# A change to a kernel

A Trainium2 kernel in Tile for eight cores. Each change is traced through the code before it is run; then its result is given, and at the end why.

## The inputs

From the reference program:

~~~python
kernel_name = 'mk_prb_d1_jaxref_r4_7df91a'
_drawn_inputs = setup_float32
def setup_float32(seed: int=0):
    np.random.seed(seed)
    _w = jnp.asarray
    def _L0_attn_setup():
        import math
        import jax, jax.numpy as jnp
        import numpy as np
        IN_F, OUT_F, HID = (1024, 1024, 1024)
        WINDOW, STRIPES = (6, 3)
        def make_sparse_mask(n_in=IN_F, n_out=OUT_F, window=WINDOW, stripes=STRIPES):
            m = np.zeros((n_in, n_out), dtype=np.float32)
            stride = int(math.sqrt(n_in))
            for k in range(stripes):
                ps = stride * k
                for i in range(0, n_in, window):
                    m[ps + i:ps + i + window, i:i + window] = 1.0
            mb = m.astype(bool)
            return jnp.asarray((mb | mb.T).astype(np.float32))
        key = jax.random.key(0)
        k1, k2, k3, k4 = jax.random.split(key, 4)
        scale = 1.0 / math.sqrt(IN_F)
        x = jax.random.normal(k1, (8, 192, IN_F), dtype=jnp.float32)
        w1 = jax.random.normal(k2, (HID, IN_F), dtype=jnp.float32) * scale
        w2 = jax.random.normal(k3, (OUT_F, HID), dtype=jnp.float32) * scale
        b2 = jax.random.normal(k4, (OUT_F,), dtype=jnp.float32) * scale
        return {'x': x, 'w1': w1, 'w2': w2, 'b2': b2, 'sparse_mask': make_sparse_mask()}
    _L0_attn_in = _L0_attn_setup()
    def _L0_ffn_setup():
        import jax, jax.numpy as jnp
        import numpy as np
        E4M3_MAX = 448.0
        E5M2_MAX = 57344.0
        EPS = 1e-12
        IN_FEATURES = 1024
        OUT_FEATURES = 1024
        BATCH, SEQ = (1, 512)
        def _amax_to_scale(amax, fp8_max):
            return fp8_max / jnp.maximum(amax, EPS)
        def _to_fp8_saturated(t, fp8_max, fp8_dtype):
            return jnp.clip(t, -fp8_max, fp8_max).astype(fp8_dtype)
        key = jax.random.key(0)
        kx, kw, kb = jax.random.split(key, 3)
        x = jax.random.normal(kx, (BATCH, SEQ, IN_FEATURES), dtype=jnp.float32)
        weight = jax.random.normal(kw, (OUT_FEATURES, IN_FEATURES), dtype=jnp.float32) * 0.02
        bias = jax.random.normal(kb, (OUT_FEATURES,), dtype=jnp.float32) * 0.02
        return {'x': x, 'weight': weight, 'bias': bias}
    _L0_ffn_in = _L0_ffn_setup()
    _d = {'L0_attn_x': _L0_attn_in['x'], 'L0_attn_w1': _L0_attn_in['w1'], 'L0_attn_w2': _L0_attn_in['w2'], 'L0_attn_b2': _L0_attn_in['b2'], 'L0_attn_sparse_mask': _L0_attn_in['sparse_mask'], 'L0_ffn_weight': _L0_ffn_in['weight'], 'L0_ffn_bias': _L0_ffn_in['bias']}
    _x0 = _d['L0_attn_x']
    _d['L0_attn_x'] = jax.random.normal(jax.random.fold_in(jax.random.key(0), 1), (8, 512, 1024), dtype=_x0.dtype)
    del _x0
    return _d
def setup_float32(seed=0):
    import zlib
    import numpy as np
    out = dict(_drawn_inputs(seed))
    spreads = {}
    factors = {'L0_attn_b2': 4.58, 'L0_ffn_bias': 3.428}
    for name, (base, spread) in spreads.items():
        noise = np.random.default_rng([zlib.crc32(name.encode()), seed]).standard_normal(out[name].shape)
        drawn = base * np.exp(spread * noise) if base else spread * noise
        out[name] = jnp.asarray(drawn.astype(out[name].dtype))
    for name, factor in factors.items():
        out[name] = (out[name] * factor).astype(out[name].dtype)
    return out
def setup_inputs():
    return {k: jnp.asarray(v).astype(jnp.bfloat16) for k, v in setup_float32(0).items()}
~~~

## The kernel

This version passes the check below.

~~~python
from concourse import mybir
from concourse.libnrt import PhysicalAddress, get_dma_mask_from_physical, logical_to_physical_core_id
from concourse.masks import make_identity
F32 = mybir.dt.float32
BF = mybir.dt.bfloat16
ALU = mybir.AluOpType
ACT = mybir.ActivationFunctionType
AX = mybir.AxisListType
CORES = ("core_a", "core_b", "hbm")
C_X = float(2**21 + 1)
C_W = float(2**20 + 1)
def input_shard_spec():
    return {
        "L0_attn_x": (CORES, None, None),
        "L0_attn_w1": (None, "core_a"),
        "L0_attn_w2": (("core_b", "hbm"), None),
        "L0_attn_sparse_mask": ("core_a", ("core_b", "hbm")),
        "L0_ffn_weight": (CORES, None),
    }
def kernel(tc, ins, outs):
    nc = tc.nc
    x_d, w1_d, w2_d = ins["L0_attn_x"], ins["L0_attn_w1"], ins["L0_attn_w2"]
    b2_d, mask_d = ins["L0_attn_b2"], ins["L0_attn_sparse_mask"]
    fw_d, fb_d = ins["L0_ffn_weight"], ins["L0_ffn_bias"]
    out_d = outs[0]
    pieces = [(i, c * 512, 512) for i in range(4) for c in range(2)][:7] + [(3, 512, 256), (3, 768, 256)]
    with (
        tc.sbuf_pool(name="const", bufs=1) as cp,
        tc.sbuf_pool(name="work", bufs=2) as wp,
        tc.psum_pool(name="ptp", bufs=2) as ptp,
        tc.psum_pool(name="pacc", bufs=5) as pacc,
        tc.psum_pool(name="psm", bufs=1) as psm,
        tc.manual_schedule(),
    ):
        fw = cp.tile([128, 1024], BF, name="fw")
        x = [cp.tile([128, 1024], BF, name=f"x{i}") for i in range(4)]
        w2 = cp.tile([128, 2, 1024], BF, name="w2")
        w1 = [cp.tile([128, 2, 512], BF, name=f"w1_{k}") for k in range(4)]
        mask = cp.tile([128, 4, 256], BF, name="mask")
        b2 = cp.tile([1, 1024], BF, name="b2")
        fb = cp.tile([1, 1024], BF, name="fb")
        attn_mine = [cp.tile([128, 256], BF, name=f"attn_mine{i}") for i in range(4)]
        attn_all = [cp.tile([128, 8, 256], BF, name=f"attn_all{i}") for i in range(4)]
        wqT_mine = [cp.tile([128, 2, 128], BF, name=f"wqT_mine{i}") for i in range(4)]
        wqT_all = [cp.tile([128, 8, 2, 128], BF, name=f"wqT_all{i}") for i in range(4)]
        wm_mine = cp.tile([1, 1], F32, name="wm_mine")
        wm_all = cp.tile([1, 8, 1], F32, name="wm_all")
        xm_mine = cp.tile([1, 1], F32, name="xm_mine")
        xm_all = cp.tile([1, 8, 1], F32, name="xm_all")
        o = [cp.tile([128, n], BF, name=f"o{j}") for j, (_, _, n) in enumerate(pieces)]
        o_all = [cp.tile([128, 8, n], BF, name=f"o_all{j}") for j, (_, _, n) in enumerate(pieces)]
        w1v = w1_d[:, :].rearrange("(k p) s -> p k s", p=128)
        def load_x(i):
            nc.sync.dma_start(out=x[i][:], in_=x_d[0, i * 128 : (i + 1) * 128, :])
        nc.sync.dma_start(out=fw[:], in_=fw_d[:, :])
        nc.sync.dma_start(out=w2[:], in_=w2_d[:, :].rearrange("(a p) d -> p a d", p=128))
        load_x(0)
        load_x(1)
        for k in range(4):
            nc.sync.dma_start(out=w1[k][:], in_=w1v[:, 2 * k : 2 * k + 2, :])
        nc.sync.dma_start(out=mask[:], in_=mask_d[:, :].rearrange("(i p) t -> p i t", p=128))
        nc.sync.dma_start(out=b2[:], in_=b2_d[:].rearrange("(o t) -> o t", o=1))
        nc.sync.dma_start(out=fb[:], in_=fb_d[:].rearrange("(o t) -> o t", o=1))
        load_x(2)
        load_x(3)
        warm = cp.tile([128, 512], BF, name="warm")
        nc.vector.memset(warm[:], 0.0)
        dummy = cp.tile([128, 8], BF, name="dummy")
        nc.scalar.activation(out=dummy[:], in_=warm[:, 0:8], func=ACT.Gelu)
        ident = cp.tile([128, 128], F32, name="ident")
        identb = cp.tile([128, 128], BF, name="identb")
        make_identity(nc, ident[:])
        nc.vector.tensor_copy(out=identb[:], in_=ident[:])
        ones = cp.tile([1, 128], F32, name="ones")
        nc.vector.memset(ones[:], 1.0)
        onesb = cp.tile([1, 128], BF, name="onesb")
        nc.vector.memset(onesb[:], 1.0)
        eps = cp.tile([128, 1], F32, name="eps")
        nc.vector.memset(eps[:], 1e-5)
        mhalf = cp.tile([128, 1], F32, name="mhalf")
        nc.vector.memset(mhalf[:], -0.5)
        for r in range(8):
            p = pacc.tile([128, 512], F32, name="acc")
            nc.tensor.matmul(p[:], warm[:, 0:128], warm[:], start=True, stop=True)
        stats = cp.tile([128, 4, 2, 6], F32, name="stats")
        mv = [cp.tile([128, 2], F32, name=f"mv{i}") for i in range(4)]
        rstd = [cp.tile([128, 1], F32, name=f"rstd{i}") for i in range(4)]
        nmr = [cp.tile([128, 1], F32, name=f"nmr{i}") for i in range(4)]
        nm = [cp.tile([128, 1], F32, name=f"nm{i}") for i in range(4)]
        ss = [cp.tile([128, 1], F32, name=f"ss{i}") for i in range(4)]
        fbB = cp.tile([128, 1024], BF, name="fbB")
        xmx = cp.tile([128, 4, 2], F32, name="xmx")
        xmn = cp.tile([128, 4, 2], F32, name="xmn")
        xnT = [cp.tile([128, 8, 128], BF, name=f"xnT{i}") for i in range(4)]
        xqT = [cp.tile([128, 8, 128], BF, name=f"xqT{i}") for i in range(4)]
        def partition_max(col, dst):
            p = psm.tile([128, 128], F32, name="sm")
            nc.tensor.transpose(p[0:1, :], col, ident[:])
            nc.vector.tensor_reduce(out=dst, in_=p[0:1, :], axis=AX.X, op=ALU.max)
        def global_scale(all_, limit, name):
            m = cp.tile([1, 1], F32, name=name + "_m")
            nc.vector.tensor_reduce(out=m[:], in_=all_[:, :, 0], axis=AX.X, op=ALU.max)
            p = psm.tile([128, 128], F32, name="sm")
            nc.tensor.matmul(p[:, 0:1], ones[:], m[:], start=True, stop=True)
            sc = cp.tile([128, 2], F32, name=name + "_s")
            nc.vector.tensor_scalar(out=sc[:, 1:2], in0=p[:, 0:1], scalar1=1e-12, scalar2=1.0 / limit,
                                    op0=ALU.max, op1=ALU.mult)
            nc.vector.reciprocal(out=sc[:, 0:1], in_=sc[:, 1:2])
            return sc
        def rstd_ops(i):
            nc.gpsimd.tensor_tensor(out=rstd[i][:], in0=rstd[i][:], in1=mhalf[:], op=ALU.pow)
            nc.gpsimd.tensor_tensor(out=nmr[i][:], in0=nm[i][:], in1=rstd[i][:], op=ALU.mult)
        def bn(i):
            for h in range(2):
                nc.vector.bn_stats(out=stats[:, i, h, :], in_=x[i][:, h * 512 : (h + 1) * 512])
            nc.vector.bn_aggr(out=mv[i][:], in_=stats[:, i, :, :])
        def bn_end(i):
            nc.vector.tensor_scalar(out=rstd[i][:], in0=mv[i][:, 1:2], scalar1=eps[:], scalar2=None, op0=ALU.add)
            nc.vector.tensor_scalar(out=nm[i][:], in0=mv[i][:, 0:1], scalar1=-1.0, scalar2=None, op0=ALU.mult)
            rstd_ops(i)
        def act_mean(i):
            nc.scalar.activation(out=fbB[:], in_=x[i][:], func=ACT.Identity, scale=-1.0 / 1024.0, accum_out=nm[i][:])
        def act_var(i):
            nc.scalar.activation(out=fbB[:], in_=x[i][:], func=ACT.Square, bias=nm[i][:], accum_out=ss[i][:])
            nc.vector.tensor_scalar(out=rstd[i][:], in0=ss[i][:], scalar1=1.0 / 1024.0, scalar2=eps[:],
                                    op0=ALU.mult, op1=ALU.add)
            rstd_ops(i)
        def fold(i):
            f = {0: x[i], 1: x[i]}
            ops = (ALU.max, ALU.min)
            for n in (512, 256, 128):
                for j in range(2):
                    t = wp.tile([128, n], BF, name=f"f{n}", bufs=2)
                    nc.vector.tensor_tensor(out=t[:], in0=f[j][:, 0:n], in1=f[j][:, n : 2 * n], op=ops[j])
                    f[j] = t
            for j in range(2):
                nc.vector.tensor_reduce(out=xmx[:, i, j : j + 1], in_=f[j][:], axis=AX.X, op=ops[j])
        def fold_norm(i):
            nc.vector.tensor_scalar(out=xmn[:, i, :], in0=xmx[:, i, :], scalar1=nm[i][:],
                                    scalar2=rstd[i][:], op0=ALU.add, op1=ALU.mult)
        xn = {}
        def normalize(i):
            xn[i] = wp.tile([128, 1024], BF, name="q")
            nc.vector.tensor_scalar(out=xn[i][:], in0=x[i][:], scalar1=rstd[i][:], scalar2=nmr[i][:],
                                    op0=ALU.mult, op1=ALU.add)
        def transposes(src):
            p = ptp.tile([128, 8, 128], BF, name="tp")
            for k in range(8):
                nc.tensor.transpose(p[:, k, :], src[:, k * 128 : (k + 1) * 128], identb[:])
            return p
        def transpose8(src, dst):
            p = transposes(src)
            nc.scalar.copy(out=dst, in_=p[:])
        with tc.collective(
            replica_groups=[list(range(8))],
            shared_outs=[t[:] for t in attn_all + wqT_all + [wm_all, xm_all] + o_all],
            sems=10 + len(pieces),
        ) as cc:
            s_wm, s_xm = cc.sems[:2]
            s_attn, s_wq, s_o = cc.sems[2:6], cc.sems[6:10], cc.sems[10:]
            def bcast(dst, src, sem):
                inc = cc.remote_dma_broadcast_einops(dst, src, remote_sem=sem, repeat="R p f -> S p R f")
                cc.wait_inc(sem, inc, acquire=[dst])
            wcol = cp.tile([128, 1], F32, name="wcol")
            nc.vector.tensor_reduce(out=wcol[:], in_=fw[:], axis=AX.X, op=ALU.max, apply_absolute_value=True)
            partition_max(wcol[:], wm_mine[:])
            bcast(wm_all[:], wm_mine[:], s_wm)
            w2T = cp.tile([128, 8, 256], BF, name="w2T")
            for h in range(2):
                transpose8(w2[:, h, :], w2T[:, :, h * 128 : (h + 1) * 128])
            bn(0)
            bn_end(0)
            bn(1)
            bn_end(1)
            normalize(0)
            fold(0)
            normalize(1)
            fold(1)
            pa = [pacc.tile([128, 512], F32, name="acc") for i in range(4)]
            def attn_mm(i, k):
                nc.tensor.matmul(pa[i][:, 0:256], w1[k // 2][:, k % 2, i * 128 : (i + 1) * 128], w2T[:, k, :],
                                 start=(k == 0), stop=(k == 7))
            for k in range(6):
                for i in range(4):
                    attn_mm(i, k)
            for i in range(4):
                for k in range(6, 8):
                    attn_mm(i, k)
            act_mean(2)
            for i in range(4):
                nc.vector.tensor_tensor(out=attn_mine[i][:], in0=pa[i][:, 0:256], in1=mask[:, i, :], op=ALU.mult)
                bcast(attn_all[i][:], attn_mine[i][:], s_attn[i])
            transpose8(xn[0], xnT[0][:])
            ws = global_scale(wm_all, 448.0, "ws")
            wsc = cp.tile([128, 1], F32, name="wsc")
            nc.vector.tensor_scalar(out=wsc[:], in0=ws[:, 0:1], scalar1=C_W, scalar2=None, op0=ALU.mult)
            wt = wp.tile([128, 1024], F32, name="v")
            nc.scalar.activation(out=wt[:], in_=fw[:], func=ACT.Abs, scale=wsc[:])
            act_var(2)
            transpose8(xn[1], xnT[1][:])
            wv = wp.tile([128, 1024], F32, name="v")
            nc.vector.tensor_scalar(out=wv[:], in0=fw[:], scalar1=ws[:, 0:1], scalar2=None, op0=ALU.mult)
            wd = wp.tile([128, 1024], F32, name="d", bufs=1)
            nc.vector.scalar_tensor_tensor(out=wd[:], in0=wt[:], scalar=C_W * 2.0**-6, in1=wv[:], op0=ALU.max, op1=ALU.subtract)
            wq = cp.tile([128, 1024], BF, name="wq")
            nc.vector.scalar_tensor_tensor(out=wq[:], in0=wt[:], scalar=C_W * 2.0**-6, in1=wd[:], op0=ALU.max, op1=ALU.subtract)
            bn(3)
            bn_end(3)
            fold(2)
            fold(3)
            for i in range(4):
                fold_norm(i)
            xcol = cp.tile([128, 1], F32, name="xcol")
            nc.vector.tensor_reduce(out=xcol[:], in_=xmn[:], axis=AX.XY, op=ALU.max, apply_absolute_value=True)
            normalize(2)
            normalize(3)
            g = [cp.tile([128, 2, 512], BF, name=f"g{i}") for i in range(4)]
            xb = [cp.tile([128, 2, 512], F32, name=f"xb{i}") for i in range(4)]
            def y_start(i, c):
                p = pacc.tile([128, 512], F32, name="acc")
                nc.tensor.matmul(p[:], onesb[:], b2[:, c * 512 : (c + 1) * 512], start=True, stop=False)
                return p
            def y_piece(p, i, c, j):
                for a in range(2):
                    nc.tensor.matmul(p[:], xnT[i][:, 4 * a + j, :], attn_all[j][:, a * 4 + 2 * c : a * 4 + 2 * c + 2, :],
                                     start=False, stop=(j == 3 and a == 1))
            def y_end(p, i, c):
                nc.scalar.activation(out=g[i][:, c, :], in_=p[:], func=ACT.Gelu)
            def y(i):
                for c in range(2):
                    p = y_start(i, c)
                    for j in range(4):
                        y_piece(p, i, c, j)
                    y_end(p, i, c)
            py = {(i, c): y_start(i, c) for i in range(2) for c in range(2)}
            def y01(j):
                for i in range(2):
                    for c in range(2):
                        y_piece(py[i, c], i, c, j)
            y01(0)
            y01(1)
            ptw = transposes(wq)
            for m in range(4):
                nc.scalar.copy(out=wqT_mine[m][:], in_=ptw[:, 2 * m : 2 * m + 2, :])
                bcast(wqT_all[m][:].rearrange("p r k n -> p r (k n)"), wqT_mine[m][:].rearrange("p k n -> p (k n)"), s_wq[m])
            y01(2)
            partition_max(xcol[:], xm_mine[:])
            bcast(xm_all[:], xm_mine[:], s_xm)
            transpose8(xn[2], xnT[2][:])
            y01(3)
            for i in range(2):
                for c in range(2):
                    y_end(py[i, c], i, c)
            transpose8(xn[3], xnT[3][:])
            for c in range(2):
                p = pacc.tile([128, 512], F32, name="acc")
                nc.tensor.matmul(p[:], onesb[:], fb[:, c * 512 : (c + 1) * 512], start=True, stop=True)
                nc.scalar.copy(out=fbB[:, c * 512 : (c + 1) * 512], in_=p[:])
            for i in range(4):
                nc.gpsimd.tensor_tensor(out=xb[i][:].rearrange("p c n -> p (c n)"), in0=x[i][:], in1=fbB[:], op=ALU.add)
            y(2)
            xs = global_scale(xm_all, 57344.0, "xs")
            inv = cp.tile([128, 1], F32, name="inv")
            nc.vector.tensor_tensor(out=inv[:], in0=xs[:, 1:2], in1=ws[:, 1:2], op=ALU.mult)
            qa = cp.tile([128, 4], F32, name="qa")
            qb = cp.tile([128, 4], F32, name="qb")
            for i in range(4):
                nc.vector.tensor_scalar(out=qa[:, i : i + 1], in0=rstd[i][:], scalar1=xs[:, 0:1], scalar2=None, op0=ALU.mult)
                nc.vector.tensor_scalar(out=qb[:, i : i + 1], in0=nmr[i][:], scalar1=xs[:, 0:1], scalar2=None, op0=ALU.mult)
            v_, q_ = {}, {}
            def quant_v(i):
                v_[i] = wp.tile([128, 1024], F32, name="v")
                nc.scalar.activation(out=v_[i][:], in_=x[i][:], func=ACT.Identity,
                                     scale=qa[:, i : i + 1], bias=qb[:, i : i + 1])
            def quant(i):
                v = v_[i]
                d = wp.tile([128, 1024], F32, name="d", bufs=1)
                nc.vector.scalar_tensor_tensor(out=d[:], in0=v[:], scalar=C_X, in1=v[:], op0=ALU.mult, op1=ALU.subtract)
                q_[i] = wp.tile([128, 1024], BF, name="q")
                nc.vector.scalar_tensor_tensor(out=q_[i][:], in0=v[:], scalar=C_X, in1=d[:], op0=ALU.mult, op1=ALU.subtract)
            def residual(i):
                for c in range(2):
                    nc.vector.tensor_tensor(out=xb[i][:, c, :], in0=g[i][:, c, :], in1=xb[i][:, c, :], op=ALU.add)
            def ffn(j):
                i, n0, n = pieces[j]
                p = pacc.tile([128, 512], F32, name="acc")
                r0, rn = n0 // 128, n // 128
                for k in range(8):
                    nc.tensor.matmul(p[:, 0:n], xqT[i][:, k, :], wqT_all[k // 2][:, r0 : r0 + rn, k % 2, :],
                                     start=(k == 0), stop=(k == 7))
                nc.vector.scalar_tensor_tensor(out=o[j][:], in0=p[:, 0:n], scalar=inv[:],
                                               in1=xb[i][:].rearrange("p c n -> p (c n)")[:, n0 : n0 + n],
                                               op0=ALU.mult, op1=ALU.add)
            quant_v(0)
            quant_v(1)
            quant(0)
            transpose8(q_[0], xqT[0][:])
            quant(1)
            residual(0)
            quant_v(2)
            ffn(0)
            transpose8(q_[1], xqT[1][:])
            ffn(1)
            quant(2)
            quant_v(3)
            residual(1)
            ffn(2)
            transpose8(q_[2], xqT[2][:])
            ffn(3)
            quant(3)
            y(3)
            residual(2)
            ffn(4)
            transpose8(q_[3], xqT[3][:])
            ffn(5)
            residual(3)
            for j in range(6, len(pieces)):
                ffn(j)
            def store(j, lo, hi, src):
                i, n0, n = pieces[j]
                nc.sync.dma_start(
                    out=out_d[lo:hi, i * 128 : (i + 1) * 128, n0 : n0 + n].rearrange("r p n -> p r n"), in_=src)
            for arm in tc.SwitchCoreId([mybir.EngineType.Pool, mybir.EngineType.SP], n=512):
                rank = arm.logical % 8
                node = arm.node_id_4
                phys = [logical_to_physical_core_id(arm.logical - rank + d, node, trn_type="TRN2") for d in range(8)]
                masks = [get_dma_mask_from_physical(phys[d], phys[0]) for d in range(8)]
                root = PhysicalAddress.from_phys(phys[0])
                for j in range(len(pieces)):
                    if rank:
                        cc.remote_dma(o_all[j][:, rank, :], o[j][:], remote_sem=s_o[j], pid=root.pnc,
                                      routing_id=root.rid, dma_engine_mask=masks[rank])
                    else:
                        store(j, 0, 1, o[j][:].rearrange("p (r n) -> p r n", r=1))
                        cc.wait_inc(s_o[j], sum(m.bit_count() for m in masks[1:]), acquire=[o_all[j][:]])
                        store(j, 1, 8, o_all[j][:, 1:8, :])
~~~

## The check

Each version is built for the chip and then run in the instruction-level simulator with its race detector on. The run must end, and the outputs must be finite and agree with the reference within bounds. A version can fail by a data race, a semaphore race, a deadlock, NaN or inf, wrong values, a read of memory that it has not written, or a refusal by the build. The simulator fills memory that was never written with NaN and refuses most reads of bytes that still belong to an earlier tile. Tile gives a tile its slot at its first write; tiles of one tag take their slots in the order in which the code first writes them, while other ready work may be reordered; a deadlock over slots is found when the kernel is built.

## Change 1, to the kernel above

~~~diff
--- before.py
+++ after.py
@@ -1,4 +1,4 @@
-from concourse import mybir
+from concourse import bass, mybir
 from concourse.libnrt import PhysicalAddress, get_dma_mask_from_physical, logical_to_physical_core_id
 from concourse.masks import make_identity
 F32 = mybir.dt.float32
@@ -13,9 +13,7 @@
     return {
         "L0_attn_x": (CORES, None, None),
         "L0_attn_w1": (None, "core_a"),
-        "L0_attn_w2": (("core_b", "hbm"), None),
-        "L0_attn_sparse_mask": ("core_a", ("core_b", "hbm")),
-        "L0_ffn_weight": (CORES, None),
+        "L0_attn_sparse_mask": ("core_a", None),
     }
 def kernel(tc, ins, outs):
     nc = tc.nc
@@ -23,7 +21,8 @@
     b2_d, mask_d = ins["L0_attn_b2"], ins["L0_attn_sparse_mask"]
     fw_d, fb_d = ins["L0_ffn_weight"], ins["L0_ffn_bias"]
     out_d = outs[0]
-    pieces = [(i, c * 512, 512) for i in range(4) for c in range(2)][:7] + [(3, 512, 256), (3, 768, 256)]
+    pieces = [(0, 0, 512), (1, 0, 512), (0, 512, 512), (2, 0, 512), (1, 512, 512), (3, 0, 512), (2, 512, 512),
+              (3, 512, 256), (3, 768, 256)]
     with (
         tc.sbuf_pool(name="const", bufs=1) as cp,
         tc.sbuf_pool(name="work", bufs=2) as wp,
@@ -36,33 +35,40 @@
         x = [cp.tile([128, 1024], BF, name=f"x{i}") for i in range(4)]
         w2 = cp.tile([128, 2, 1024], BF, name="w2")
         w1 = [cp.tile([128, 2, 512], BF, name=f"w1_{k}") for k in range(4)]
-        mask = cp.tile([128, 4, 256], BF, name="mask")
+        mask = cp.tile([128, 4, 2, 128], BF, name="mask")
         b2 = cp.tile([1, 1024], BF, name="b2")
         fb = cp.tile([1, 1024], BF, name="fb")
-        attn_mine = [cp.tile([128, 256], BF, name=f"attn_mine{i}") for i in range(4)]
-        attn_all = [cp.tile([128, 8, 256], BF, name=f"attn_all{i}") for i in range(4)]
-        wqT_mine = [cp.tile([128, 2, 128], BF, name=f"wqT_mine{i}") for i in range(4)]
-        wqT_all = [cp.tile([128, 8, 2, 128], BF, name=f"wqT_all{i}") for i in range(4)]
+        CI = [(c, m) for c in range(2) for m in range(2)]
+        attn_mine = {cm: cp.tile([128, 2, 128], BF, name=f"attn_mine{cm[0]}{cm[1]}") for cm in CI}
+        attn_all = {cm: cp.tile([128, 8, 2, 128], BF, name=f"attn_all{cm[0]}{cm[1]}") for cm in CI}
+        wqT_mine = {cm: cp.tile([128, 4, 64], BF, name=f"wqT_mine{cm[0]}{cm[1]}") for cm in CI}
+        wqT_all = {cm: cp.tile([128, 8, 4, 64], BF, name=f"wqT_all{cm[0]}{cm[1]}") for cm in CI}
         wm_mine = cp.tile([1, 1], F32, name="wm_mine")
+        wm_copy = cp.tile([1, 1], F32, name="wm_copy")
         wm_all = cp.tile([1, 8, 1], F32, name="wm_all")
         xm_mine = cp.tile([1, 1], F32, name="xm_mine")
         xm_all = cp.tile([1, 8, 1], F32, name="xm_all")
         o = [cp.tile([128, n], BF, name=f"o{j}") for j, (_, _, n) in enumerate(pieces)]
-        o_all = [cp.tile([128, 8, n], BF, name=f"o_all{j}") for j, (_, _, n) in enumerate(pieces)]
+        o_all = [cp.tile([128, 7, n], BF, name=f"o_all{j}") for j, (_, _, n) in enumerate(pieces)]
+        pid = nc.sync.partition_id()
+        quarter = pid % 4
         w1v = w1_d[:, :].rearrange("(k p) s -> p k s", p=128)
-        def load_x(i):
+        maskv = mask_d[:, :].rearrange("(i p) t -> p i t", p=128)
+        for i in range(2):
             nc.sync.dma_start(out=x[i][:], in_=x_d[0, i * 128 : (i + 1) * 128, :])
-        nc.sync.dma_start(out=fw[:], in_=fw_d[:, :])
-        nc.sync.dma_start(out=w2[:], in_=w2_d[:, :].rearrange("(a p) d -> p a d", p=128))
-        load_x(0)
-        load_x(1)
+        for c in range(2):
+            nc.sync.dma_start(out=fw[c * 64 : (c + 1) * 64, :], in_=fw_d[bass.ds(pid * 64 + c * 512, 64), :])
+        nc.sync.dma_start(out=fb[:], in_=fb_d[:].rearrange("(o t) -> o t", o=1))
+        nc.sync.dma_start(out=b2[:], in_=b2_d[:].rearrange("(o t) -> o t", o=1))
+        for i in range(2, 4):
+            nc.sync.dma_start(out=x[i][:], in_=x_d[0, i * 128 : (i + 1) * 128, :])
+        for c in range(2):
+            nc.sync.dma_start(out=w2[:, c, :], in_=w2_d[bass.ds(quarter * 128 + c * 512, 128), :])
+        nc.sync.dma_start(out=wm_copy[:], in_=wm_mine[:])
         for k in range(4):
             nc.sync.dma_start(out=w1[k][:], in_=w1v[:, 2 * k : 2 * k + 2, :])
-        nc.sync.dma_start(out=mask[:], in_=mask_d[:, :].rearrange("(i p) t -> p i t", p=128))
-        nc.sync.dma_start(out=b2[:], in_=b2_d[:].rearrange("(o t) -> o t", o=1))
-        nc.sync.dma_start(out=fb[:], in_=fb_d[:].rearrange("(o t) -> o t", o=1))
-        load_x(2)
-        load_x(3)
+        for c in range(2):
+            nc.sync.dma_start(out=mask[:, :, c, :], in_=maskv[:, :, bass.ds(quarter * 128 + c * 512, 128)])
         warm = cp.tile([128, 512], BF, name="warm")
         nc.vector.memset(warm[:], 0.0)
         dummy = cp.tile([128, 8], BF, name="dummy")
@@ -79,28 +85,27 @@
         nc.vector.memset(eps[:], 1e-5)
         mhalf = cp.tile([128, 1], F32, name="mhalf")
         nc.vector.memset(mhalf[:], -0.5)
-        for r in range(8):
-            p = pacc.tile([128, 512], F32, name="acc")
-            nc.tensor.matmul(p[:], warm[:, 0:128], warm[:], start=True, stop=True)
+        def pe_warm(count):
+            p = psm.tile([128, 512], F32, name="sm")
+            for _ in range(count):
+                nc.tensor.matmul(p[:], warm[:, 0:128], warm[:], start=True, stop=True)
         stats = cp.tile([128, 4, 2, 6], F32, name="stats")
         mv = [cp.tile([128, 2], F32, name=f"mv{i}") for i in range(4)]
         rstd = [cp.tile([128, 1], F32, name=f"rstd{i}") for i in range(4)]
+        nm = [cp.tile([128, 1], F32, name=f"nm{i}") for i in range(4)]
         nmr = [cp.tile([128, 1], F32, name=f"nmr{i}") for i in range(4)]
-        nm = [cp.tile([128, 1], F32, name=f"nm{i}") for i in range(4)]
         ss = [cp.tile([128, 1], F32, name=f"ss{i}") for i in range(4)]
-        fbB = cp.tile([128, 1024], BF, name="fbB")
-        xmx = cp.tile([128, 4, 2], F32, name="xmx")
-        xmn = cp.tile([128, 4, 2], F32, name="xmn")
+        xmx = cp.tile([128, 4], F32, name="xmx")
         xnT = [cp.tile([128, 8, 128], BF, name=f"xnT{i}") for i in range(4)]
         xqT = [cp.tile([128, 8, 128], BF, name=f"xqT{i}") for i in range(4)]
         def partition_max(col, dst):
-            p = psm.tile([128, 128], F32, name="sm")
-            nc.tensor.transpose(p[0:1, :], col, ident[:])
-            nc.vector.tensor_reduce(out=dst, in_=p[0:1, :], axis=AX.X, op=ALU.max)
+            p = psm.tile([128, 512], F32, name="sm")
+            nc.tensor.transpose(p[0:1, 0:128], col, ident[:])
+            nc.vector.tensor_reduce(out=dst, in_=p[0:1, 0:128], axis=AX.X, op=ALU.max)
         def global_scale(all_, limit, name):
             m = cp.tile([1, 1], F32, name=name + "_m")
             nc.vector.tensor_reduce(out=m[:], in_=all_[:, :, 0], axis=AX.X, op=ALU.max)
-            p = psm.tile([128, 128], F32, name="sm")
+            p = psm.tile([128, 512], F32, name="sm")
             nc.tensor.matmul(p[:, 0:1], ones[:], m[:], start=True, stop=True)
             sc = cp.tile([128, 2], F32, name=name + "_s")
             nc.vector.tensor_scalar(out=sc[:, 1:2], in0=p[:, 0:1], scalar1=1e-12, scalar2=1.0 / limit,
@@ -114,35 +119,27 @@
             for h in range(2):
                 nc.vector.bn_stats(out=stats[:, i, h, :], in_=x[i][:, h * 512 : (h + 1) * 512])
             nc.vector.bn_aggr(out=mv[i][:], in_=stats[:, i, :, :])
-        def bn_end(i):
             nc.vector.tensor_scalar(out=rstd[i][:], in0=mv[i][:, 1:2], scalar1=eps[:], scalar2=None, op0=ALU.add)
             nc.vector.tensor_scalar(out=nm[i][:], in0=mv[i][:, 0:1], scalar1=-1.0, scalar2=None, op0=ALU.mult)
             rstd_ops(i)
-        def act_mean(i):
-            nc.scalar.activation(out=fbB[:], in_=x[i][:], func=ACT.Identity, scale=-1.0 / 1024.0, accum_out=nm[i][:])
-        def act_var(i):
-            nc.scalar.activation(out=fbB[:], in_=x[i][:], func=ACT.Square, bias=nm[i][:], accum_out=ss[i][:])
-            nc.vector.tensor_scalar(out=rstd[i][:], in0=ss[i][:], scalar1=1.0 / 1024.0, scalar2=eps[:],
+        def act_stats(i):
+            junk = wp.tile([128, 1024], BF, name="q")
+            nc.scalar.activation(out=junk[:], in_=x[i][:], func=ACT.Identity, scale=-1.0 / 1024.0, accum_out=nm[i][:])
+            nc.scalar.activation(out=junk[:], in_=x[i][:], func=ACT.Square, bias=nm[i][:], accum_out=ss[i][:])
+        def act_stats_end(i):
+            nc.gpsimd.tensor_scalar(out=rstd[i][:], in0=ss[i][:], scalar1=1.0 / 1024.0, scalar2=eps[:],
                                     op0=ALU.mult, op1=ALU.add)
             rstd_ops(i)
-        def fold(i):
-            f = {0: x[i], 1: x[i]}
-            ops = (ALU.max, ALU.min)
-            for n in (512, 256, 128):
-                for j in range(2):
-                    t = wp.tile([128, n], BF, name=f"f{n}", bufs=2)
-                    nc.vector.tensor_tensor(out=t[:], in0=f[j][:, 0:n], in1=f[j][:, n : 2 * n], op=ops[j])
-                    f[j] = t
-            for j in range(2):
-                nc.vector.tensor_reduce(out=xmx[:, i, j : j + 1], in_=f[j][:], axis=AX.X, op=ops[j])
-        def fold_norm(i):
-            nc.vector.tensor_scalar(out=xmn[:, i, :], in0=xmx[:, i, :], scalar1=nm[i][:],
-                                    scalar2=rstd[i][:], op0=ALU.add, op1=ALU.mult)
-        xn = {}
+        xf, xn = {}, {}
+        def center(i):
+            xf[i] = wp.tile([128, 1024], F32, name="v")
+            nc.gpsimd.tensor_scalar(out=xf[i][:], in0=x[i][:], scalar1=rstd[i][:], scalar2=nmr[i][:],
+                                    op0=ALU.mult, op1=ALU.add)
+        def absmax(i):
+            nc.vector.tensor_reduce(out=xmx[:, i : i + 1], in_=xf[i][:], axis=AX.X, op=ALU.max, apply_absolute_value=True)
         def normalize(i):
             xn[i] = wp.tile([128, 1024], BF, name="q")
-            nc.vector.tensor_scalar(out=xn[i][:], in0=x[i][:], scalar1=rstd[i][:], scalar2=nmr[i][:],
-                                    op0=ALU.mult, op1=ALU.add)
+            nc.scalar.activation(out=xn[i][:], in_=x[i][:], func=ACT.Identity, scale=rstd[i][:], bias=nmr[i][:])
         def transposes(src):
             p = ptp.tile([128, 8, 128], BF, name="tp")
             for k in range(8):
@@ -153,169 +150,196 @@
             nc.scalar.copy(out=dst, in_=p[:])
         with tc.collective(
             replica_groups=[list(range(8))],
-            shared_outs=[t[:] for t in attn_all + wqT_all + [wm_all, xm_all] + o_all],
+            shared_outs=[t[:] for t in [*attn_all.values(), *wqT_all.values(), wm_all, xm_all, *o_all]],
             sems=10 + len(pieces),
         ) as cc:
             s_wm, s_xm = cc.sems[:2]
-            s_attn, s_wq, s_o = cc.sems[2:6], cc.sems[6:10], cc.sems[10:]
+            s_attn = dict(zip(CI, cc.sems[2:6]))
+            s_wq = dict(zip(CI, cc.sems[6:10]))
+            s_o = cc.sems[10:]
             def bcast(dst, src, sem):
                 inc = cc.remote_dma_broadcast_einops(dst, src, remote_sem=sem, repeat="R p f -> S p R f")
                 cc.wait_inc(sem, inc, acquire=[dst])
+            pe_warm(10)
+            bn(0)
+            bn(1)
             wcol = cp.tile([128, 1], F32, name="wcol")
             nc.vector.tensor_reduce(out=wcol[:], in_=fw[:], axis=AX.X, op=ALU.max, apply_absolute_value=True)
             partition_max(wcol[:], wm_mine[:])
+            center(0)
             bcast(wm_all[:], wm_mine[:], s_wm)
+            act_stats(3)
+            bn(2)
+            center(1)
+            absmax(0)
+            fbB = cp.tile([128, 1024], BF, name="fbB")
+            for c in range(2):
+                p = pacc.tile([128, 512], F32, name="acc")
+                nc.tensor.matmul(p[:], onesb[:], fb[:, c * 512 : (c + 1) * 512], start=True, stop=True)
+                nc.scalar.copy(out=fbB[:, c * 512 : (c + 1) * 512], in_=p[:])
             w2T = cp.tile([128, 8, 256], BF, name="w2T")
             for h in range(2):
                 transpose8(w2[:, h, :], w2T[:, :, h * 128 : (h + 1) * 128])
-            bn(0)
-            bn_end(0)
-            bn(1)
-            bn_end(1)
-            normalize(0)
-            fold(0)
-            normalize(1)
-            fold(1)
+            center(2)
+            absmax(1)
+            act_stats_end(3)
+            center(3)
             pa = [pacc.tile([128, 512], F32, name="acc") for i in range(4)]
             def attn_mm(i, k):
                 nc.tensor.matmul(pa[i][:, 0:256], w1[k // 2][:, k % 2, i * 128 : (i + 1) * 128], w2T[:, k, :],
                                  start=(k == 0), stop=(k == 7))
-            for k in range(6):
+            for k in range(4):
+                for i in range(4):
+                    attn_mm(i, k)
+            ws = global_scale(wm_all, 448.0, "ws")
+            wsc = cp.tile([128, 1], F32, name="wsc")
+            nc.vector.tensor_scalar(out=wsc[:], in0=ws[:, 0:1], scalar1=C_W, scalar2=None, op0=ALU.mult)
+            for k in range(4, 6):
                 for i in range(4):
                     attn_mm(i, k)
             for i in range(4):
                 for k in range(6, 8):
                     attn_mm(i, k)
-            act_mean(2)
-            for i in range(4):
-                nc.vector.tensor_tensor(out=attn_mine[i][:], in0=pa[i][:, 0:256], in1=mask[:, i, :], op=ALU.mult)
-                bcast(attn_all[i][:], attn_mine[i][:], s_attn[i])
+            def attn_out(c):
+                for m in range(2):
+                    for h in range(2):
+                        i = 2 * m + h
+                        nc.vector.tensor_tensor(out=attn_mine[c, m][:, h, :], in0=pa[i][:, c * 128 : (c + 1) * 128],
+                                                in1=mask[:, i, c, :], op=ALU.mult)
+                    bcast(attn_all[c, m][:].rearrange("p r h t -> p r (h t)"),
+                          attn_mine[c, m][:].rearrange("p h t -> p (h t)"), s_attn[c, m])
+            normalize(0)
+            normalize(1)
             transpose8(xn[0], xnT[0][:])
-            ws = global_scale(wm_all, 448.0, "ws")
-            wsc = cp.tile([128, 1], F32, name="wsc")
-            nc.vector.tensor_scalar(out=wsc[:], in0=ws[:, 0:1], scalar1=C_W, scalar2=None, op0=ALU.mult)
+            transpose8(xn[1], xnT[1][:])
+            attn_out(0)
+            absmax(2)
+            absmax(3)
+            xcol = cp.tile([128, 1], F32, name="xcol")
+            nc.vector.tensor_reduce(out=xcol[:], in_=xmx[:], axis=AX.X, op=ALU.max)
+            partition_max(xcol[:], xm_mine[:])
+            bcast(xm_all[:], xm_mine[:], s_xm)
+            attn_out(1)
             wt = wp.tile([128, 1024], F32, name="v")
             nc.scalar.activation(out=wt[:], in_=fw[:], func=ACT.Abs, scale=wsc[:])
-            act_var(2)
-            transpose8(xn[1], xnT[1][:])
             wv = wp.tile([128, 1024], F32, name="v")
             nc.vector.tensor_scalar(out=wv[:], in0=fw[:], scalar1=ws[:, 0:1], scalar2=None, op0=ALU.mult)
             wd = wp.tile([128, 1024], F32, name="d", bufs=1)
             nc.vector.scalar_tensor_tensor(out=wd[:], in0=wt[:], scalar=C_W * 2.0**-6, in1=wv[:], op0=ALU.max, op1=ALU.subtract)
             wq = cp.tile([128, 1024], BF, name="wq")
             nc.vector.scalar_tensor_tensor(out=wq[:], in0=wt[:], scalar=C_W * 2.0**-6, in1=wd[:], op0=ALU.max, op1=ALU.subtract)
-            bn(3)
-            bn_end(3)
-            fold(2)
-            fold(3)
-            for i in range(4):
-                fold_norm(i)
-            xcol = cp.tile([128, 1], F32, name="xcol")
-            nc.vector.tensor_reduce(out=xcol[:], in_=xmn[:], axis=AX.XY, op=ALU.max, apply_absolute_value=True)
-            normalize(2)
-            normalize(3)
             g = [cp.tile([128, 2, 512], BF, name=f"g{i}") for i in range(4)]
             xb = [cp.tile([128, 2, 512], F32, name=f"xb{i}") for i in range(4)]
+            def bias(i, c):
+                cs = slice(c * 512, (c + 1) * 512)
+                nc.gpsimd.tensor_tensor(out=xb[i][:, c, :], in0=x[i][:, cs], in1=fbB[:, cs], op=ALU.add)
             def y_start(i, c):
                 p = pacc.tile([128, 512], F32, name="acc")
                 nc.tensor.matmul(p[:], onesb[:], b2[:, c * 512 : (c + 1) * 512], start=True, stop=False)
                 return p
-            def y_piece(p, i, c, j):
+            def y_piece(p, i, c, m):
                 for a in range(2):
-                    nc.tensor.matmul(p[:], xnT[i][:, 4 * a + j, :], attn_all[j][:, a * 4 + 2 * c : a * 4 + 2 * c + 2, :],
-                                     start=False, stop=(j == 3 and a == 1))
+                    for h in range(2):
+                        nc.tensor.matmul(p[:], xnT[i][:, 4 * a + 2 * m + h, :], attn_all[c, m][:, a * 4 : a * 4 + 4, h, :],
+                                         start=False, stop=(m == 1 and a == 1 and h == 1))
             def y_end(p, i, c):
                 nc.scalar.activation(out=g[i][:, c, :], in_=p[:], func=ACT.Gelu)
-            def y(i):
+            def y(i, c):
+                p = y_start(i, c)
+                for m in range(2):
+                    y_piece(p, i, c, m)
+                y_end(p, i, c)
+            py = [y_start(i, 0) for i in range(2)]
+            for m in range(2):
+                for i in range(2):
+                    y_piece(py[i], i, 0, m)
+            for i in range(2):
+                y_end(py[i], i, 0)
+            normalize(2)
+            normalize(3)
+            transpose8(xn[2], xnT[2][:])
+            transpose8(xn[3], xnT[3][:])
+            y(2, 0)
+            ptw = transposes(wq)
+            for c, m in CI:
+                nc.scalar.copy(out=wqT_mine[c, m][:], in_=ptw[:, 4 * m : 4 * m + 4, c * 64 : (c + 1) * 64])
+                bcast(wqT_all[c, m][:].rearrange("p r k n -> p r (k n)"),
+                      wqT_mine[c, m][:].rearrange("p k n -> p (k n)"), s_wq[c, m])
+            for i in range(4):
                 for c in range(2):
-                    p = y_start(i, c)
-                    for j in range(4):
-                        y_piece(p, i, c, j)
-                    y_end(p, i, c)
-            py = {(i, c): y_start(i, c) for i in range(2) for c in range(2)}
-            def y01(j):
-                for i in range(2):
-                    for c in range(2):
-                        y_piece(py[i, c], i, c, j)
-            y01(0)
-            y01(1)
-            ptw = transposes(wq)
-            for m in range(4):
-                nc.scalar.copy(out=wqT_mine[m][:], in_=ptw[:, 2 * m : 2 * m + 2, :])
-                bcast(wqT_all[m][:].rearrange("p r k n -> p r (k n)"), wqT_mine[m][:].rearrange("p k n -> p (k n)"), s_wq[m])
-            y01(2)
-            partition_max(xcol[:], xm_mine[:])
-            bcast(xm_all[:], xm_mine[:], s_xm)
-            transpose8(xn[2], xnT[2][:])
-            y01(3)
-            for i in range(2):
-                for c in range(2):
-                    y_end(py[i, c], i, c)
-            transpose8(xn[3], xnT[3][:])
-            for c in range(2):
-                p = pacc.tile([128, 512], F32, name="acc")
-                nc.tensor.matmul(p[:], onesb[:], fb[:, c * 512 : (c + 1) * 512], start=True, stop=True)
-                nc.scalar.copy(out=fbB[:, c * 512 : (c + 1) * 512], in_=p[:])
-            for i in range(4):
-                nc.gpsimd.tensor_tensor(out=xb[i][:].rearrange("p c n -> p (c n)"), in0=x[i][:], in1=fbB[:], op=ALU.add)
-            y(2)
+                    bias(i, c)
+            y(3, 0)
             xs = global_scale(xm_all, 57344.0, "xs")
             inv = cp.tile([128, 1], F32, name="inv")
-            nc.vector.tensor_tensor(out=inv[:], in0=xs[:, 1:2], in1=ws[:, 1:2], op=ALU.mult)
             qa = cp.tile([128, 4], F32, name="qa")
             qb = cp.tile([128, 4], F32, name="qb")
-            for i in range(4):
+            def quant_scale(i):
                 nc.vector.tensor_scalar(out=qa[:, i : i + 1], in0=rstd[i][:], scalar1=xs[:, 0:1], scalar2=None, op0=ALU.mult)
                 nc.vector.tensor_scalar(out=qb[:, i : i + 1], in0=nmr[i][:], scalar1=xs[:, 0:1], scalar2=None, op0=ALU.mult)
             v_, q_ = {}, {}
             def quant_v(i):
                 v_[i] = wp.tile([128, 1024], F32, name="v")
-                nc.scalar.activation(out=v_[i][:], in_=x[i][:], func=ACT.Identity,
-                                     scale=qa[:, i : i + 1], bias=qb[:, i : i + 1])
+                if i == 0:
+                    nc.vector.tensor_scalar(out=v_[i][:], in0=x[i][:], scalar1=qa[:, i : i + 1], scalar2=qb[:, i : i + 1],
+                                            op0=ALU.mult, op1=ALU.add)
+                else:
+                    nc.scalar.activation(out=v_[i][:], in_=x[i][:], func=ACT.Identity,
+                                         scale=qa[:, i : i + 1], bias=qb[:, i : i + 1])
             def quant(i):
                 v = v_[i]
                 d = wp.tile([128, 1024], F32, name="d", bufs=1)
                 nc.vector.scalar_tensor_tensor(out=d[:], in0=v[:], scalar=C_X, in1=v[:], op0=ALU.mult, op1=ALU.subtract)
                 q_[i] = wp.tile([128, 1024], BF, name="q")
                 nc.vector.scalar_tensor_tensor(out=q_[i][:], in0=v[:], scalar=C_X, in1=d[:], op0=ALU.mult, op1=ALU.subtract)
-            def residual(i):
-                for c in range(2):
-                    nc.vector.tensor_tensor(out=xb[i][:, c, :], in0=g[i][:, c, :], in1=xb[i][:, c, :], op=ALU.add)
+            def residual(i, c):
+                nc.vector.tensor_tensor(out=xb[i][:, c, :], in0=g[i][:, c, :], in1=xb[i][:, c, :], op=ALU.add)
             def ffn(j):
                 i, n0, n = pieces[j]
                 p = pacc.tile([128, 512], F32, name="acc")
-                r0, rn = n0 // 128, n // 128
+                c, r0, rn = n0 // 512, n0 % 512 // 64, n // 64
                 for k in range(8):
-                    nc.tensor.matmul(p[:, 0:n], xqT[i][:, k, :], wqT_all[k // 2][:, r0 : r0 + rn, k % 2, :],
+                    nc.tensor.matmul(p[:, 0:n], xqT[i][:, k, :], wqT_all[c, k // 4][:, r0 : r0 + rn, k % 4, :],
                                      start=(k == 0), stop=(k == 7))
                 nc.vector.scalar_tensor_tensor(out=o[j][:], in0=p[:, 0:n], scalar=inv[:],
                                                in1=xb[i][:].rearrange("p c n -> p (c n)")[:, n0 : n0 + n],
                                                op0=ALU.mult, op1=ALU.add)
+            quant_scale(0)
             quant_v(0)
+            nc.vector.tensor_tensor(out=inv[:], in0=xs[:, 1:2], in1=ws[:, 1:2], op=ALU.mult)
+            for i in range(1, 4):
+                quant_scale(i)
+            quant(0)
             quant_v(1)
-            quant(0)
             transpose8(q_[0], xqT[0][:])
+            residual(0, 0)
             quant(1)
-            residual(0)
             quant_v(2)
             ffn(0)
             transpose8(q_[1], xqT[1][:])
+            y(0, 1)
+            residual(1, 0)
+            residual(0, 1)
             ffn(1)
             quant(2)
             quant_v(3)
-            residual(1)
             ffn(2)
             transpose8(q_[2], xqT[2][:])
+            y(1, 1)
+            residual(2, 0)
+            residual(1, 1)
             ffn(3)
             quant(3)
-            y(3)
-            residual(2)
             ffn(4)
             transpose8(q_[3], xqT[3][:])
+            y(2, 1)
+            residual(3, 0)
+            residual(2, 1)
             ffn(5)
-            residual(3)
-            for j in range(6, len(pieces)):
-                ffn(j)
+            ffn(6)
+            y(3, 1)
+            residual(3, 1)
+            ffn(7)
+            ffn(8)
             def store(j, lo, hi, src):
                 i, n0, n = pieces[j]
                 nc.sync.dma_start(
@@ -328,9 +352,9 @@
                 root = PhysicalAddress.from_phys(phys[0])
                 for j in range(len(pieces)):
                     if rank:
-                        cc.remote_dma(o_all[j][:, rank, :], o[j][:], remote_sem=s_o[j], pid=root.pnc,
+                        cc.remote_dma(o_all[j][:, rank - 1, :], o[j][:], remote_sem=s_o[j], pid=root.pnc,
                                       routing_id=root.rid, dma_engine_mask=masks[rank])
                     else:
                         store(j, 0, 1, o[j][:].rearrange("p (r n) -> p r n", r=1))
                         cc.wait_inc(s_o[j], sum(m.bit_count() for m in masks[1:]), acquire=[o_all[j][:]])
-                        store(j, 1, 8, o_all[j][:, 1:8, :])
+                        store(j, 1, 8, o_all[j][:])
~~~

### Trace

1. The diff, hunk by hunk.
 - Import and shard spec: `bass` is added. `L0_attn_w2` and `L0_ffn_weight` are whole on every core; mask is split by `core_a` only.
 - `pieces`: reordered, still nine.
 - Tiles: `attn_*` and `wqT_*` are keyed by (c, m). New `wm_copy`. `o_all` holds 7 slots.
 - Loads: `pid`, `quarter`, dynamic slices, a new order, and one SBUF-to-SBUF DMA `wm_copy` <- `wm_mine`.
 - `pe_warm` uses tag `sm`, now [128, 512] F32.
 - Statistics: `act_stats`, `center` on gpsimd (tag `v`), `absmax`, `normalize` on ScalarE (tag `q`).
 - Body: attention by halves, earlier xm exchange, y per (i, c), ffn per 64-row blocks.
 - Output: `rank - 1` and a 7-row store.

2. Dynamic slices: do they stay in bounds and select the right rows? For pid 0 `fw` takes rows 0..63 and 512..575; for pid 3, 192..255 and 704..767; for pid 7, 448..511 and 960..1023. The eight cores cover 1024 rows once. For `w2`, quarter 0 takes 0..127 and 512..639, and quarter 3 takes 384..511 and 896..1023. The mask columns use the same offsets, and its 512 rows give i = 0..3. All in bounds.

3. New name `wm_copy`: who writes its source before the read? The line is `nc.sync.dma_start(out=wm_copy[:], in_=wm_mine[:])`, in the load block after `w2`. Earlier lines mentioning `wm_mine` contain only `cp.tile([1, 1], F32, name="wm_mine")`, which writes nothing. The sole writer is `partition_max(wcol[:], wm_mine[:])`, whose `tensor_reduce(out=dst, ...)` is traced far later, after `pe_warm(10)`, `bn(0)` and `bn(1)`.

4. Can the later write be what the DMA waits for? Dependencies are recorded as each instruction is traced, from the tile's access history. When the DMA is traced, that history holds no write, so no read-after-write edge exists. The later reduce instead gets a write-after-read edge on the DMA. The copy looks meant to hold the sync queue until the maximum exists, but its place in the code reverses that edge. `tc.manual_schedule()` does not invent the missing edge.

5. What bytes does the read find? `wm_mine` gets its slot at its first write, and that write comes later. So the DMA reads a tile with no content: no slot yet, or four bytes never written, which the simulator holds as NaN. `wm_copy` has no reader, so the value reaches no output; the fault is the read itself. It occurs on every core and every schedule.

6. Remaining places: PSUM. `ptp` is 2 x 2 KiB, `pacc` 5 x 2 KiB, `psm` 1 x 2 KiB: eight banks, full but not over. `pe_warm` writes ten times with `start=True` into one `sm` tile that nobody reads; the next `sm` tile is the transpose in `partition_max`, on the same queue, and the slot release covers it.

7. Tag `acc` order: two `fbB` tiles, four `pa`, then two `py`. Does `py[1]` starve? With four `pa` live one slot is left, taken by `py[0]`; `py[1]` waits for `pa[0]`, last read by `attn_out(1)` on VectorE. That needs only `pa` and the mask, and VectorE reaches it after the xm reduce, whose transpose stands before `py` on TensorE. No cycle.

8. Tag `v` (2 slots): `center(2)` waits for `absmax(0)`, `center(3)` for `absmax(1)`, `wt` for `absmax(2)`, `wv` for `absmax(3)`, `v_[0]` for the `wd`/`wq` chain; each release stands earlier on VectorE. Tag `q`: junk, `xn[0]`, `xn[1]`, `xn[2]`, `xn[3]`, `q_[0]`. `xn[2]` waits for the transposes of `xn[0]`, already on TensorE. These orders drain.

9. Attention indices. `attn_all[c, m][:, r, h, t]` holds row a*512 + (2m+h)*128 + p and column c*512 + (r%4)*128 + t. `y_piece` pairs `xnT[i][:, 4 * a + 2 * m + h, :]` with ranks a*4..a*4+3: 4 x 128 = 512 columns. Start comes from the b2 matmul; stop is at m = a = h = 1. The contraction is complete.

10. FFN indices. `wqT_all[c, k // 4][:, r, k % 4, n]` is row c*512 + r*64 + n. Piece 0 has r0 = 0, rn = 8; piece 7 (n0 = 512, n = 256) has r0 = 0, rn = 4; piece 8 has r0 = 4, rn = 4. Correct columns. `residual` precedes each piece that uses its half: (0,1) before `ffn(2)`, (1,1) before `ffn(4)`, (2,1) before `ffn(6)`, (3,1) before `ffn(7)`.

11. Operand legality: the new gpsimd `tensor_scalar` lines touch only SBUF, as they must, since the Trainium skill's PSUM page bars GpSimd from PSUM. Their pointer scalars `rstd`, `nmr`, `eps` are F32 [128, 1]. `rstd[3]` is written by `act_stats_end(3)` before `center(3)`, and `bn(2)` before `center(2)`.

12. Output: rank 1 writes slot 0 and rank 7 slot 6; the root stores rows 1..7 from seven slots. The semaphore sum over `masks[1:]` is unchanged.

13. Weighing. The rearranged arithmetic and slot orders close. What stays is the read of `wm_mine` ahead of its only writer, early on the sync queue and certain. A build that treats the slotless tile as a refusal or an unsatisfiable wait is possible, but the printed lines show most directly a read of memory not written. The forecast is that the version fails there.

Verdict before the run: it reads memory that it has not written, or goes out of bounds (chance of passing: 5 in 100).

### Result

The version read memory that it had not written, or went out of bounds.

~~~text
concourse.bass_interp.WorkerFailure: Worker process crashed during simulation: 1 (exit code 1), 2 (exit code 1), 3 (exit code 1), 4 (exit code 1), 5 (exit code 1), 6 (exit code 1), 7 (exit code 1), 8 (exit code 1)
Worker 1 raised RuntimeError: Attempt to read data for sbuf tensor wm_mine_140 (id: 35) accessed memory that's uninitialized
(The other workers' errors are in this exception's `raised`, and on stderr.)
~~~

## Trying a fix

Steps 3 to 5 found it: wm_mine_140 in the message is the `in_` of the copy into `wm_copy`, traced before `partition_max` writes it. The copy must follow that write, and the `w1` and `mask` loads it was to hold must move with it.

~~~diff
--- before.py
+++ after.py
@@ -65,9 +65,4 @@
         for c in range(2):
             nc.sync.dma_start(out=w2[:, c, :], in_=w2_d[bass.ds(quarter * 128 + c * 512, 128), :])
-        nc.sync.dma_start(out=wm_copy[:], in_=wm_mine[:])
-        for k in range(4):
-            nc.sync.dma_start(out=w1[k][:], in_=w1v[:, 2 * k : 2 * k + 2, :])
-        for c in range(2):
-            nc.sync.dma_start(out=mask[:, :, c, :], in_=maskv[:, :, bass.ds(quarter * 128 + c * 512, 128)])
         warm = cp.tile([128, 512], BF, name="warm")
         nc.vector.memset(warm[:], 0.0)
@@ -167,4 +162,9 @@
             nc.vector.tensor_reduce(out=wcol[:], in_=fw[:], axis=AX.X, op=ALU.max, apply_absolute_value=True)
             partition_max(wcol[:], wm_mine[:])
+            nc.sync.dma_start(out=wm_copy[:], in_=wm_mine[:])
+            for k in range(4):
+                nc.sync.dma_start(out=w1[k][:], in_=w1v[:, 2 * k : 2 * k + 2, :])
+            for c in range(2):
+                nc.sync.dma_start(out=mask[:, :, c, :], in_=maskv[:, :, bass.ds(quarter * 128 + c * 512, 128)])
             center(0)
             bcast(wm_all[:], wm_mine[:], s_wm)
~~~

The copy now has a read-after-write edge on the reduce, and the seven DMAs keep their order. `w1` and `mask` are still written before `attn_mm` and `attn_out` read them. The maximum needs only `fw`, loaded earlier on the sync queue, so no wait cycle arises. No tile is added. The remaining risk is a later fault that the early crash hid, in the rearranged exchanges; the recount found none. Chance of passing: 85 in 100.

The patched version passed the check.

The run confirms that the uninitialized read is gone and that no second fault was hidden behind it; the patched version was not run on a chip. The patch cures the fault and keeps the hold on the sync queue and the rest of the change. Only the copy had to move to end the uninitialized read; the `w1` and `mask` loads had to move only to stay behind it, and the copy was not tried alone. The forecast's "The maximum needs only `fw`" holds for loaded inputs; the transpose in `partition_max` also reads `ident`. No other printed line needs the same repair.

## Why change 1 failed

Tile orders an access by the accesses traced before it, so a read gets a read-after-write edge only from a write that stands earlier in the code. Before the change the only reader of `wm_mine` was `bcast`, which stood directly after `partition_max`, and no load touched that tile.

On a chip the four stale bytes would reach only `wm_copy`, which no line reads, so no output would be wrong. What would be lost is the hold on the sync queue, which matters for timing alone. The checker objects; the result would not be harmed.

The trace in hindsight. The forecast before the first run was right, and steps 3 to 5 decided it. The result settles the doubt in step 13 between a build refusal and a simulated read: the build gave a program, and the read stopped it. Step 5 left open whether the read would find no slot or unwritten bytes; the message reports uninitialized memory. The crash left the indices of steps 9, 10 and 12 without a verdict. The patched version ran through them and passed, with only the copy and the `w1` and mask loads at a later place.

To carry over. When a dummy DMA is added to hold a queue until a value exists, check that the line writing its source is traced before it; placed earlier, the DMA gets no wait for that write and reads what the tile held before, which here was unwritten memory.
